# A change to a kernel

A Trainium2 kernel in raw Bass. Each change is traced through the code before it is run; then its result is given, and at the end why.

## The inputs

From the reference program:

~~~python
kernel_name = 'mk_decoder_preln_d1_seqx_r8_d85b9a'
~~~

The reference program's inputs, by name, type and shape:

~~~text
x: float32 [16, 56, 128]
ctx_1024: float32 [16, 1500, 128]
fside_BxS2_0: float32 [16, 1500]
L0_attn_qkv_w: float32 [384, 128]
L0_attn_qkv_b: float32 [384]
L0_attn_proj_w: float32 [128, 128]
L0_attn_proj_b: float32 [128]
L0_xattn_Wq: float32 [128, 128]
L0_xattn_Wk: float32 [128, 128]
L0_xattn_Wv: float32 [128, 128]
L0_xattn_Wo: float32 [128, 128]
L0_ffn_Wg: float32 [128, 32]
L0_ffn_W1: float32 [32, 128, 64]
L0_ffn_W2: float32 [32, 64, 128]
L0_ffn_W3: float32 [32, 128, 64]
L0_ffn_Ws1: float32 [128, 128]
L0_ffn_Ws2: float32 [128, 128]
L0_ffn_Ws3: float32 [128, 128]
~~~

## The kernel

This version passes the check below. Parts that the changes do not touch are left out, as marked.

~~~python
from contextlib import ExitStack
import numpy as np
import concourse.bass as bass
from concourse import mybir
from concourse.alu_op_type import AluOpType as ALU
F32 = mybir.dt.float32
F16 = mybir.dt.float16
U32 = mybir.dt.uint32
ACT = mybir.ActivationFunctionType
AX = mybir.AxisListType
B, S, D, H = 16, 56, 128, 16
HD = D // H
NKEY, KT = 1500, 12
KP = NKEY // KT
T = B * S
TT = T // 128
# ... lines 17 to 25 left out
CAP = 4 * T * TOPK // NE
# ... lines 27 to 30 left out
EPS = 1e-5
HALF = T // 2
NFIRST, NREST = 4, 4 * (G - 1)
PARTS = [((0, 4), (4, B)), ((0, 4), (4, B // 2), (B // 2, B))]
# ... lines 35 to 60 stand in the diff
    return isinstance(r, int) and 3 * r + c < EARLY
def self_uses(j):
    return [u for u, lag in (("tr", 3), ("sel", 2)) if 0 <= j - lag < B] + ["out"] * (j == OUT_STEP)
def self_index(r, c, use):
    j = 2 * r + c if isinstance(r, int) else c
    n = sum(len(self_uses(k)) for k in range(j)) + self_uses(j).index(use)
# ... lines 67 to 71 left out
def build(nc, x_d, ctx_d, bias_d, qkv_w, qkv_b, proj_w, proj_b, wq, wk, wv, wo,
          wg, w1, w2, w3, ws1, ws2, ws3, out_d):
    with ExitStack() as stack:
        sb = lambda n, s, d: stack.enter_context(nc.sbuf_tensor(n, s, d))
        sem = lambda n: stack.enter_context(nc.semaphore(n))
        ident = sb("ident", [128, 128], F32)
        identh = sb("identh", [128, 128], F16)
# ... lines 79 to 82 left out
        zero = sb("zero", [128, 1, 1], F32)
        ones_h = sb("ones_h", [128, 128], F16)
        before = sb("before", [128, 128], F16)
        pairsel = sb("pairsel", [64, NP, 2, HE], F16)
# ... lines 87 to 89 left out
        wt1 = sb("wt1", [128, 8, 128], F16)
        wt2 = sb("wt2", [128, 8, 128], F16)
        wk3 = sb("wk3", [128, 2, G, 3, 32], F16)
# ... lines 93 to 95 left out
        bv = sb("bv", [S, D], F32)
        bp = sb("bp", [128, D], F32)
        xs = sb("xs", [128, TT, D], F32)
        xn = sb("xn", [128, TT, D], F32)
# ... lines 100 to 103 left out
        xt1 = sb("xt1", [128, T], F16)
        xt2 = sb("xt2", [128, T], F16)
        q1 = sb("q1", [128, T], F16)
        q2 = sb("q2", [128, T], F16)
        attn = sb("attn", [128, T], F32)
        qs = sb("qs", [SELF_ROWS, B, H, S], F16)
        late = sb("late", [128, 2, T], F32)
        qd = [late[:].rearrange("p a t -> p (a t)").bitcast(F16).rearrange("p (b h q) -> p b h q", b=B, h=HG),
              sb("qd2", [128, B, HG, S], F16)[:]]
        xt32, yt = late[:, 0], late[:, 1]
        qsb = [sb(f"qsb{n}", [128, H, S], F16) for n in range(3)]
# ... lines 115 to 122 stand in the diff
        bh = sb("bh", [KP, B, KT], F16)
        bh32 = sb("bh32", [KP, B, KT], F32)
        bres = sb("bres", [KP, B, KT], F32)
        brow = sb("brow", [KT, B, KP], F16)
# ... lines 127 to 129 left out
        mrow = sb("mrow", [8, 112], F16)
        mself = sb("mself", [112, B, 8], F32)
        mrow_self = sb("mrow_self", [128, 112], F16)
        osb = sb("osb", [128, 224], F32)
        rec = sb("rec", [S, 4, 4], F32)
        tok = sb("tok", [128, D], F32)
        flat = lambda t, d, n, o=0: t[:].rearrange("p a b -> p (a b)").bitcast(d)[:, o:o + n]
        wf = [flat(ks[1], F32, 384, 384 * n).rearrange("p (a b) -> p a b", a=3) for n in range(NW)]
        wh = [flat(ks[2], F16, 768, 2048 + 768 * n).rearrange("p (h a b) -> p h a b", h=2, a=3) for n in range(NW)]
        u1_sb = [flat(v[1], F16, HALF, 2 * HALF * 2 + HALF * n) for n in range(2)]
        u2_sb = [flat(v[2], F16, HALF, 2 * HALF * 2 + HALF * n) for n in range(2)]
# ... lines 141 to 143 left out
        logit = flat(ctx[1], F32, 224).rearrange("p (j e) -> p j e", e=NE)
        prob = flat(ctx[1], F32, 224, 224).rearrange("p (j e) -> p j e", e=NE)
        chosen = flat(ctx[1], F32, 224, 448).rearrange("p (j e) -> p j e", e=NE)
        gate = flat(ctx[1], F32, 224, 672).rearrange("p (j e) -> p j e", e=NE)
        eq = flat(ctx[2], F32, 896).rearrange("p (j k e) -> p j k e", j=TT, k=TOPK)
        top8 = flat(ctx[2], F32, 56, 896).rearrange("p (j k) -> p j k", k=8)
        idx8 = flat(ctx[2], U32, 56, 960).rearrange("p (j k) -> p j k", k=8)
        idxf = flat(ctx[2], F32, 56, 1024).rearrange("p (j k) -> p j k", k=8)
        rmax = flat(ctx[2], F32, TT, 1088)
        rsum = flat(ctx[2], F32, TT, 1096)
        rrec = flat(ctx[2], F32, TT, 1104)
        chosen_h = flat(ks[2], F16, 224).rearrange("p (j e) -> p j e", e=NE)
        gpair = flat(ks[2], F16, 448, 256).rearrange("p (j e) -> p j e", e=64)
        gt = flat(ks[2], F16, T, 1024)[0:64]
        ps = stack.enter_context(nc.psum_tensor("ps", [128, 8, 512], F32))
# ... lines 159 to 198 left out
        mselfr_ok = sem("mselfr_ok")
        mself_row = sem("mself_row")
        st_done = sem("st_done")
        exp_done = sem("exp_done")
# ... lines 203 to 209 stand in the diff
        o_psum = sem("o_psum")
        xb_ok = sem("xb_ok")
        x_ok = sem("x_ok")
        bias_step = sem("bias_step")
        bt_psum = sem("bt_psum")
        brow_ok = sem("brow_ok")
# ... lines 216 to 221 stand in the diff
        mrow_in = [sem(f"mrow_in{n}") for n in range(3)]
        mx_psum = sem("mx_psum")
        mx_read = sem("mx_read")
        mcol_ok = sem("mcol_ok")
# ... lines 226 to 251 left out
        X = ((0, 512), (512, T))
# ... lines 253 to 258 left out
        def use_filled(r, c, use):
            if early(r, c):
                return prep_psum, len(PREP) * (3 * r + c) + PREP.index(use) + 1
            return misc_done, batch_index(r, c, use) + 1
        def use_read(r, c, use):
# ... lines 264 to 269 stand in the diff
            return ps[:, ((6, 0, 1) if 3 * r + c == 2 else (6, 4, 5))[j], :]
        block = stack.enter_context(nc.Block())
        @block.sync
        def _(sp):
# ... lines 274 to 282 left out
            sp.dma_start(bv[:], row(qkv_b[256:384]).to_broadcast([S, D])).then_inc(b_loaded, 16)
            sp.dma_start(bp[:], row(proj_b).to_broadcast([128, D])).then_inc(b_loaded, 16)
            sp.dma_start(wg_sb[:], wg).then_inc(b_loaded, 16)
            sp.dma_start(bcol[:], bias_d.rearrange("b (p t) -> p b t", t=KT)).then_inc(bias_loaded, 16)
            def load_ctx(r, c):
                if not live(r, c):
                    return
                if not isinstance(r, int) or 3 * r + c >= 3:
                    sp.wait_ge(ch_ok, 3 * r + c - 2)
                else:
                    sp.wait_ge(ctx_clear, 1)
                sp.dma_start(ctx[c % 3][0:KP], ctx_d[3 * r + c].rearrange("(p t) d -> p t d", t=KT)
# ... lines 295 to 300 stand in the diff
                    a = 1
                sp.wait_ge(qd_ok[k], 5 * n + 5 if k < 2 else 5)
                for g in range(G):
                    for row0, part in ((0, 0), (32, 0), (64, 1)):
                        sp.dma_start(qs[row0:row0 + 32, a:z, HG * g:HG * g + HG, :],
                                     qd[part][32 * g:32 * g + 32, a:z]).then_inc(qs_ok[k], 16)
            def key_stacks(r, c):
                n, b = c % 3, 3 * r + c
                for g in range(G):
                    sp.dma_start(ks[n][96:97, g, :].rearrange("o (t k) -> o t k", t=KT),
                                 brow[:, bass.ds(b, 1), :]).then_inc((rest_ok if g else first_ok)[n], 16)
                sp.wait_ge(*use_read(r, c, "K2"))
                for g in range(G):
                    for row0, part in ((0, 0), (32, 1), (64, 0)):
                        sp.dma_start(ks[n][row0:row0 + 32, g, :], k12[32 * g:32 * g + 32, part, :]
                                     ).then_inc((rest_ok if g else first_ok)[n], 16)
            def load_queries(r, c):
# ... lines 318 to 320 left out
                else:
                    sp.wait_ge(qs_ok[1], 2 * 12 * 16)
                    sp.wait_ge(qs_ok[2], 12 * 16)
# ... lines 324 to 338 stand in the diff
                for row0, part in ((0, 0), (32, 0), (64, 1)):
                    sp.dma_start(qsb[0][row0:row0 + 32, HG * g:HG * g + HG, :],
                                 qd[part][32 * g:32 * g + 32, 0]).then_inc(q0_ok[g], 16)
            query_stacks(1, 0)
            load_queries(0, 1)
            sp.wait_ge(st_done, B)
# ... lines 345 to 355 stand in the diff
                    sp.dma_start(qsb[(c + 1) % 3][97:98].rearrange("o (k h) q -> o k (h q)", k=8), mrow[:]
                                 ).then_inc(mrow_in[(c + 1) % 3], 16)
            iteration(0, -1)
# ... lines 359 to 365 stand in the diff
                iteration(4, c)
            def load_experts(n, a, b_, c_):
                for k, w in enumerate((a, b_, c_)):
# ... lines 369 to 371 left out
            sp.wait_ge(st_done, B + KT * (B - 2))
# ... lines 373 to 382 left out
            with sp.Fori(1, NP // NW, 1) as r:
# ... lines 384 to 393 left out
        def _(pool):
# ... lines 395 to 401 left out
            memset(zero[:], 0.0)
# ... lines 403 to 406 left out
            nc.gpsimd.tensor_copy(identh[:], ident[:]).then_inc(ident_ok, 1)
# ... lines 408 to 412 left out
            for n in range(3):
                last = memset(ctx[n][96:128], 0.0)
# ... lines 415 to 420 left out
                                        ).then_inc(rstd_ok, 1)
            def split_ctx(r, c):
                if not live(r, c):
# ... lines 424 to 438 stand in the diff
            step(memset(ks[2][96:ROWS].rearrange("p g k -> p (g k)").bitcast(F32), TWO_BIGS))
            split_ctx(0, 0)
            pool.wait_ge(ch_ok, 1)
# ... lines 442 to 473 left out
            with pool.Fori(1, 4, 1) as r:
# ... lines 475 to 478 left out
            def split_experts(u, n, it):
# ... lines 480 to 482 left out
                nc.gpsimd.tensor_tensor(wh[n][:, 0], wf[n][:], zero[:].to_broadcast([128, 3, 128]), ALU.add
                                        ).then_inc(wh_step, 1)
                pool.wait_ge(wh_step, u + 1)
                nc.gpsimd.tensor_tensor(wh[n][:, 1], wf[n][:], wh[n][:, 0], ALU.subtract
                                        ).then_inc(wh_ok, 1)
            rstd_of(2, 0)
            pool.wait_ge(st_done, B + KT * (B - 1))
# ... lines 490 to 492 left out
            with pool.Fori(1, NP // NW, 1) as r:
# ... lines 494 to 497 left out
        def _(pe):
            mm, tr = nc.tensor.matmul, nc.tensor.transpose
            pe.wait_ge(ident_ok, 1)
            pe.wait_ge(w_loaded, 6 * 16)
            for half in range(2):
                for n in range(4):
                    last = tr(ps[:, half, 128 * n:128 * n + 128], wnat[:, 4 * half + n], ident[:])
                last.then_inc(wt_psum, 1)
            def transpose_norm(n, half, bank, done):
                a, z = X[half]
                pe.wait_ge(xn_ok, TT * n + z // 128)
                for j in range(a // 128, z // 128):
                    last = tr(ps[:, bank, 128 * j - a:128 * j - a + 128], xn[:, j], ident[:])
                last.then_inc(done, 1)
            def project(weight, half, bank, done):
                cols = slice(HALF * half, HALF * half + HALF)
                split_matmul(ps[:, bank, 0:HALF], wt1[:, weight], wt2[:, weight],
                             xt1[:, cols], xt2[:, cols]).then_inc(done, 1)
            def out_project(n, half, out, done):
                a, z = X[half]
                for j in range(a // 128, z // 128):
# ... lines 519 to 542 stand in the diff
            def value_project(r, c, j):
                if early(r, c):
                    pe.wait_ge(*use_read(r, c, f"K{j}"))
                else:
# ... lines 547 to 556 stand in the diff
            pe.wait_ge(xt2_ok, 2)
            for half in range(2):
                project(SELF_W, half, 4 + half, q_psum)
            pe.wait_ge(b_loaded, 5 * 16)
# ... lines 561 to 574 left out
            def self_maxima(r):
                for k in range(4):
# ... lines 577 to 579 left out
                    for pair in range(8):
                        last = mm(ps[0:112, k, S * pair:S * pair + S],
                                  qs[0:96, bass.ds(b, 1), 2 * pair:2 * pair + 2, :].rearrange("p o h q -> p (o h q)"),
                                  kself[0:96, pair // 2, bass.ds(S * b, S)], start=True, stop=True)
# ... lines 584 to 590 stand in the diff
            for b in range(B):
# ... lines 592 to 610 stand in the diff
            pe.wait_ge(prep_read["V"], 6)
            def times_v(vt, pt, keys, first, last_):
                for quad in range(4):
                    mm(obank[32 * quad:32 * quad + 27, 0:168], vt[0:keys, 27 * quad:27 * quad + 27],
# ... lines 615 to 620 left out
            def pick_heads():
# ... lines 622 to 624 left out
                last.then_inc(misc_done, 1)
            def self_step(r, c):
                j, k = 2 * r + c, c % 2
                if self_live(r, c):
# ... lines 629 to 639 left out
                    mm(mbank[k][0:S, 0:D], xt1[:, tokens], wt1[:, SELF_W + 2], start=True, stop=False)
                    mm(mbank[k][0:S, 0:D], xt1[:, tokens], wt2[:, SELF_W + 2], start=False, stop=False)
                    mm(mbank[k][0:S, 0:D], xt2[:, tokens], wt1[:, SELF_W + 2], start=False, stop=True
                       ).then_inc(vself_psum, 1)
                if self_live(r, c - 3):
                    pe.wait_ge(misc_read, self_index(r, c, "tr"))
                    tr(misc[:, 0:128], tok[:], ident[:]).then_inc(misc_done, 1)
                if self_live(r, c - 1):
# ... lines 648 to 651 left out
                    times_v(v[2][:, 1 - k], p[1 - k], KP, True, True)
                if self_live(r, c - 2):
                    pe.wait_ge(misc_read, self_index(r, c, "sel"))
                    pe.wait_ge(o_read, j - 1)
                    pick_heads()
                if isinstance(r, int) and j == OUT_STEP:
                    pe.wait_ge(misc_read, self_index(r, c, "out"))
                    out_project(0, 0, misc, misc_done)
# ... lines 660 to 669 left out
            with pe.Fori(0, 5, 1) as r:
# ... lines 671 to 674 left out
            def router_logits(half, bank):
                a, z = TILES[half]
                pe.wait_ge(xt1_ok, 5 + half)
                for j in range(a, z):
                    last = mm(bank[:, NE * (j - a):NE * (j - a) + NE], xt32[:, 128 * j:128 * j + 128], wg_sb[:],
                              start=True, stop=True)
                return last
# ... lines 682 to 688 stand in the diff
                b, n = 3 * r + c + off, (c + off) % 3
                pair, part = k // 3, k % 3
                if isinstance(r, int) and b == 0 and k % 6 == 0:
                    pe.wait_ge(q0_ok[k // 6], 48)
                elif k == 0:
# ... lines 694 to 700 left out
                mm(mbank[k % 2][0:112, 0:CH], qsb[n][0:ROWS - 1, 2 * pair:2 * pair + 2].rearrange("p h q -> p (h q)"),
                   ks[n][0:ROWS - 1, pair // 2, CH * part:CH * part + CH], start=True, stop=True).then_inc(mx_psum, 1)
            def pv_tile(r, c, t):
                tile = B + KT * (3 * r + c) + t
                pe.wait_ge(exp_done, tile + 1)
                if t == 0:
# ... lines 707 to 720 stand in the diff
                        if tail(r, c, use) == "out":
                            out_project(1, 0, misc, misc_done)
                        if tail(r, c, use) == "norm":
                            transpose_norm(2, 0, 6, misc_done)
                        if tail(r, c, use) == "logits":
                            router_logits(0, misc).then_inc(misc_done, 1)
                        if use == "sel":
                            pe.wait_ge(o_read, B + 3 * r + c)
                            pick_heads()
                        elif use == "tr":
                            tr(misc[:, 0:128], tok[:], ident[:]).then_inc(misc_done, 1)
                        elif use == "mt":
                            pe.wait_ge(mcol_ok, 3 * r + c + 2)
                            tr(misc[0:8, 0:112], mcol[:], ident[0:112, 0:112]).then_inc(misc_done, 1)
                    if live(r, c):
                        if s == 0:
                            pe.wait_ge(mrow_in[c % 3], 16 * (r + c // 3 + 1))
                        pe.wait_ge(exp_done, B + KT * (3 * r + c) + s - 1)
                        for g in range(G):
                            last = mm(sbank[s % 2][0:KP, g // 2, 224 * (g % 2):224 * (g % 2) + 224],
                                      ks[c % 3][0:ROWS, g, KP * s:KP * s + KP],
# ... lines 742 to 745 left out
                    if live(r, c + off0):
                        max_chunk(r, c, off0, k0)
                    if s == 0 and live(r, c - 1):
                        pv_tile(r, c - 1, KT - 1)
                    if s > 0 and live(r, c):
                        pv_tile(r, c, s - 1)
                    if live(r, c + off1):
# ... lines 753 to 759 stand in the diff
            pe.wait_ge(prep_read["V"], 9)
            iteration(0, -1)
            pe.wait_ge(q2_ok, 4)
            iteration(0, 0)
            with pe.Fori(0, 4, 1) as r:
# ... lines 765 to 768 left out
            pe.wait_ge(misc_read, misc_index(4, 4, "tr") + 1)
# ... lines 770 to 772 left out
            def hidden(u, n, half, part):
                cols = slice(HALF * half, HALF * half + HALF)
                if part == 0 and not (isinstance(u, int) and u == 0):
                    pe.wait_ge(u_ok, 2 * u + half - 1)
                if part == 0 and half == 0:
                    pe.wait_ge(wh_ok, u + 1)
                return split_matmul(hb[half][part], wh[n][:, 0, part], wh[n][:, 1, part], xt1[:, cols], xt2[:, cols])
# ... lines 780 to 813 left out
            for j in range(TT):
                last = tr(ps[0:64, 5, :].bitcast(F16)[:, 128 * j:128 * j + 128], gpair[:, j], identh[:])
# ... lines 816 to 827 left out
            with pe.Fori(1, NP // NW, 1) as r:
# ... lines 829 to 833 left out
            for half, (a, z) in enumerate(OUT_TILES):
                pe.wait_ge(yt_ok, half + 1)
                for j in range(a, z):
                    last = tr(ps[:, half, 128 * (j - a):128 * (j - a) + 128], yt[:, 128 * j:128 * j + 128], ident[:])
                last.then_inc(yt_psum, 1)
        @block.scalar
        def _(act):
            A = nc.scalar.activation
            for half in range(2):
                act.wait_ge(wt_psum, half + 1)
                src = ps[:, half, :].rearrange("p (n e) -> p n e", n=4)
                if half == 0:
                    A(wk3[:, 0], src[:, SELF_W + 1].rearrange("p (g a c) -> p g a c", g=G, a=1).to_broadcast([128, G, 3, 32]),
# ... lines 847 to 849 left out
            def norm_out(n, half, bank, done, count):
                a, z = X[half]
                act.wait_ge(done, count)
                if n == 2:
                    A(xt32[:, a:z], ps[:, bank, 0:z - a], ACT.Copy)
                A(xt1[:, a:z], ps[:, bank, 0:z - a], ACT.Copy).then_inc(xt1_ok, 1)
# ... lines 856 to 882 left out
            def take_keys(r, c, j):
                act.wait_ge(*use_filled(r, c, f"K{j}"))
# ... lines 885 to 888 left out
                A(k12[:, 0, CH * j:CH * j + CH], use_bank(r, c, j)[:, 0:CH], ACT.Copy).then_inc(k1_ok, 1)
            def take_values(r, c, j):
                act.wait_ge(*use_filled(r, c, f"V{j}"))
                A(v[c % 3][0:KP, 4 * j:4 * j + 4, :].rearrange("p t (h e) -> p t h e", h=H)[:, :, :, 0:HD],
# ... lines 893 to 899 stand in the diff
                last = A(brow[:, 4 * k:4 * k + 4, :],
# ... lines 901 to 911 stand in the diff
                if self_live(r, c):
                    act.wait_ge(st_done, j + 1)
                    if not (isinstance(r, int) and j < 2):
# ... lines 915 to 917 left out
                if self_live(r, c - 3):
                    act.wait_ge(misc_done, self_index(r, c, "tr") + 1)
                    A(attn[:, bass.ds(S * (j - 3), S)], misc[:, 0:S], ACT.Copy).then_inc(misc_read, 1)
                if self_live(r, c - 1):
                    act.wait_ge(pv_done, j)
                    if self_live(r, c - 2):
                        act.wait_ge(misc_done, self_index(r, c, "sel") + 1)
# ... lines 925 to 934 left out
            for c in (0, 1, 2):
                self_step(0, c)
            with act.Fori(0, 5, 1) as r:
                for c in (3, 4):
# ... lines 939 to 949 stand in the diff
                i = 3 * r + c
                for s in range(KT):
                    use = MISC[s]
                    if used(r, c, use):
                        if tail(r, c, use) == "norm":
                            norm_out(2, 0, 6, misc_done, misc_index(r, c, use) + 1)
                        elif use[0] in "KV":
                            take[use[0]](r, c + 2, int(use[1]))
                        elif use == "tr":
                            act.wait_ge(misc_done, misc_index(r, c, use) + 1)
                            A(attn[:, bass.ds(S * (i - 1), S)], misc[:, 0:S], ACT.Copy).then_inc(misc_read, 1)
                        elif use == "mt":
                            act.wait_ge(misc_done, misc_index(r, c, use) + 1)
                            A(mrow[:], misc[0:8, 0:112], ACT.Copy, scale=1.0 / BIG).then_inc(misc_read, 1)
                    if live(r, c):
                        tile = B + KT * i + s
                        act.wait_ge(st_done, tile + 1)
                        act.wait_ge(pv_done, tile - 1)
                        A(p[s % 2][0:KP].rearrange("p (a c) -> p a c", a=2), sbank[s % 2][0:KP, :, 0:448],
                          ACT.Exp, scale=SCALE,
                          bias=bres[:, bass.ds(i, 1), s:s + 1].rearrange("p o t -> p (o t)")).then_inc(exp_done, 1)
                    if s == 0 and live(r, c - 1):
# ... lines 972 to 978 stand in the diff
            iteration(0, -1)
            second_queries(1, 2)
            iteration(0, 0)
            with act.Fori(0, 4, 1) as r:
# ... lines 983 to 1008 left out
            with act.Fori(2, NP + 1, 1) as u:
# ... lines 1010 to 1018 left out
        def _(dve):
# ... lines 1020 to 1032 left out
            def norm_apply(n, half):
                dve.wait_ge(rstd_ok, 2 * n + half + 1)
                for j in range(*TILES[half]):
                    V.tensor_scalar(xn[:, j], xs[:, j], mv[:, j, 0:1], rstd[:, j:j + 1],
                                    ALU.subtract, ALU.mult).then_inc(xn_ok, 1)
            def norm_out(n, half, bank, done):
                a, z = X[half]
                dve.wait_ge(xt1_ok, 2 * n + half + 1)
                V.tensor_tensor(xt2[:, a:z], ps[:, bank, 0:z - a], xt1[:, a:z], ALU.subtract).then_inc(done, 1)
            def first_queries(n, k):
# ... lines 1043 to 1048 left out
                V.tensor_tensor(qd[0][:, a:z],
                                q1[:].rearrange("p (b o q) -> p b o q", b=B, o=1)[:, a:z].to_broadcast(shape),
                                headmask[:].rearrange("p (a h b) -> p a h b", a=1, b=1).to_broadcast(shape),
                                ALU.mult).then_inc(qd_ok[k], 1)
            def add_to_x(tiles, bank, done):
                a, z = tiles
                V.tensor_tensor(xs[:, a:z], xs[:, a:z],
                                bank[:, 0:128 * (z - a)].rearrange("p (j d) -> p j d", d=D), ALU.add
# ... lines 1057 to 1060 left out
            for half in range(2):
                norm_apply(0, half)
            dve.wait_ge(grp_ok, 1)
            V.tensor_reduce(headmask[:], grp[:].rearrange("p g h -> p h g"), axis=AX.X, op=ALU.add).then_inc(mask_ok, 1)
            for half in range(2):
                dve.wait_ge(wt1_ok, half + 1)
                if half == 0:
                    V.tensor_tensor(wk3[:, 1], ps[:, 0, 128:256].rearrange("p (g a c) -> p g a c", g=G, a=1)
                                    .to_broadcast([128, G, 3, 32]), wk3[:, 0], ALU.subtract)
                V.tensor_tensor(wt2[:, 4 * half:4 * half + 4], ps[:, half, :].rearrange("p (n e) -> p n e", n=4),
                                wt1[:, 4 * half:4 * half + 4], ALU.subtract).then_inc(wt2_ok, 1)
# ... lines 1072 to 1078 left out
            V.scalar_tensor_tensor(bres[:].rearrange("p b t -> p (b t)"), bh32[:].rearrange("p b t -> p (b t)"),
                                   -BIG / SQ, bcol[:].rearrange("p b t -> p (b t)"), ALU.mult, ALU.add
                                   ).then_inc(bias_step, 1)
            dve.wait_ge(b_loaded, 5 * 16)
            for half in range(2):
                cols = slice(HALF * half, HALF * half + HALF)
                dve.wait_ge(q1_ok, half + 1)
                V.scalar_tensor_tensor(q2[:, cols], ps[:, 4 + half, 0:HALF], bq[:, 0:1], q1[:, cols],
                                       ALU.add, ALU.subtract).then_inc(q2_ok, 1)
            dve.wait_ge(mask_ok, 1)
            first_queries(0, 0)
            for u in range(2 * G):
                g, cols = u // 2, slice(HALF * (u % 2), HALF * (u % 2) + HALF)
                dve.wait_ge(ks1_ok, u + 1)
# ... lines 1093 to 1108 stand in the diff
                    dve.wait_ge(mself_psum, b + 1)
                    V.tensor_reduce(mself[:, bass.ds(b, 1), :].rearrange("p o k -> p (o k)"),
                                    ps[0:112, k, 0:8 * S].rearrange("p (k s) -> p k s", k=8),
                                    axis=AX.X, op=ALU.max, negate=True).then_inc(mself_ok, 1)
# ... lines 1113 to 1126 stand in the diff
            def normalize(batches):
                part = misc[0:S, 0:144].rearrange("p (k a e) -> p k a e", k=4, a=4)
                V.reciprocal(rec[:], part[:, :, :, HD]).then_inc(norm_step, 1)
                dve.wait_ge(norm_step, batches + 1)
                V.tensor_tensor(tok[0:S, 0:96].rearrange("p (a k e) -> p k a e", a=4, k=3), part[:, 0:3, :, 0:HD],
                                rec[:, 0:3, :].rearrange("p k (a o) -> p k a o", o=1).to_broadcast([S, 3, 4, HD]),
                                ALU.mult)
                V.tensor_tensor(tok[0:S, 96:128].rearrange("p (a e) -> p a e", a=4), part[:, 3, :, 0:HD],
                                rec[:, 3, :].rearrange("p (a o) -> p a o", o=1).to_broadcast([S, 4, HD]),
                                ALU.mult).then_inc(misc_read, 1)
            def self_step(r, c):
                j, k = 2 * r + c, c % 2
                if self_live(r, c):
# ... lines 1140 to 1142 left out
                    V.tensor_tensor(v[2][0:S, k].rearrange("p (h e) -> p h e", h=H)[:, :, 0:HD],
                                    mbank[k][0:S, 0:D].rearrange("p (h e) -> p h e", h=H),
                                    bv[:].rearrange("p (h e) -> p h e", h=H), ALU.add).then_inc(vself_ok, 1)
                if self_live(r, c - 2):
                    dve.wait_ge(misc_done, self_index(r, c, "sel") + 1)
                    normalize(j - 2)
                if isinstance(r, int) and j == OUT_STEP:
                    dve.wait_ge(xb_ok, 1)
                    dve.wait_ge(misc_done, self_index(r, c, "out") + 1)
                    add_to_x(TILES[0], misc, misc_read)
                    dve.wait_ge(misc_read, self_index(r, c, "out") + 1)
                    norm_stats(1, 0)
                if isinstance(r, int) and j == OUT_STEP + 1:
                    norm_apply(1, 0)
                if isinstance(r, int) and j == OUT_STEP + 3:
                    norm_out(1, 0, 4, xt2_ok)
                if isinstance(r, int) and j == OUT_STEP + 4:
                    dve.wait_ge(q1_ok, 3)
                    V.tensor_tensor(q2[:, 0:HALF], ps[:, 5, 0:HALF], q1[:, 0:HALF], ALU.subtract).then_inc(q2_ok, 1)
# ... lines 1162 to 1168 left out
            with dve.Fori(0, 5, 1) as r:
                for c in (3, 4):
                    self_step(r, c)
            for c in range(3, 9):
                self_step(5, c)
            dve.wait_ge(o_psum, 1)
# ... lines 1175 to 1184 stand in the diff
                steps[0] += 1
                ins.then_inc(rt_step, 1)
                dve.wait_ge(rt_step, steps[0])
            def shifted_logits(half, bank, done, count):
                j = slice(*TILES[half])
                n = j.stop - j.start
                lg = bank[:, 0:n * NE].rearrange("p (j e) -> p j e", e=NE)
                step(V.tensor_reduce(rmax[:, j], lg, axis=AX.X, op=ALU.max))
                V.tensor_tensor(logit[:, j], lg, rmax[:, j].rearrange("p (j o) -> p j o", o=1).to_broadcast([128, n, NE]),
                                ALU.subtract).then_inc(done, 1)
                dve.wait_ge(done, count)
            def route(half, part):
                j = slice(*TILES[half])
                n = j.stop - j.start
                if part == 1:
                    dve.wait_ge(rt_exp, half + 1)
                    step(V.tensor_reduce(rsum[:, j], prob[:, j], axis=AX.X, op=ALU.add))
                    step(V.reciprocal(rrec[:, j], rsum[:, j]))
                    step(V.tensor_tensor(prob[:, j], prob[:, j],
                                         rrec[:, j].rearrange("p (j o) -> p j o", o=1).to_broadcast([128, n, NE]), ALU.mult))
                if part == 2:
# ... lines 1206 to 1212 left out
                if part == 3:
                    step(V.tensor_tensor(eq[:, j],
                                         idxf[:, j, 0:TOPK].rearrange("p j (k o) -> p j k o", o=1).to_broadcast([128, n, TOPK, NE]),
                                         expert_no[:].rearrange("p (a b e) -> p a b e", a=1, b=1).to_broadcast([128, n, TOPK, NE]),
                                         ALU.is_equal))
                if part == 4:
                    step(V.tensor_reduce(chosen[:, j], eq[:, j].rearrange("p j k e -> p j e k"), axis=AX.X, op=ALU.add))
                    V.tensor_copy(chosen_h[:, j], chosen[:, j])
                    step(V.tensor_tensor(gate[:, j], prob[:, j], chosen[:, j], ALU.mult))
            def iteration(r, c):
                i = 3 * r + c
                for s in range(KT):
                    use = MISC[s]
                    if used(r, c, use):
                        if tail(r, c, use) == "out":
                            dve.wait_ge(misc_done, misc_index(r, c, use) + 1)
                            add_to_x(TILES[0], misc, misc_read)
                            dve.wait_ge(misc_read, misc_index(r, c, use) + 1)
                            norm_stats(2, 0)
                        elif tail(r, c, use) == "norm":
                            norm_out(2, 0, 6, misc_read)
                        elif tail(r, c, use) == "logits":
# ... lines 1235 to 1241 stand in the diff
                            normalize(B + i - 1)
                    if isinstance(r, int) and i == -1 and s == 9:
                        dve.wait_ge(q1_ok, 4)
                        V.tensor_tensor(q2[:, HALF:T], ps[:, 3, 0:HALF], q1[:, HALF:T], ALU.subtract).then_inc(q2_ok, 1)
                    if isinstance(r, int) and i == B - 2 and s == 3:
                        norm_apply(2, 0)
                    if isinstance(r, int) and i == B - 1 and s in (4, 5, 7, 8):
                        route(0, (4, 5, 7, 8).index(s) + 1)
                    for off, k in chunks(s):
                        if not live(r, c + off):
# ... lines 1252 to 1266 left out
            with dve.Fori(0, 4, 1) as r:
# ... lines 1268 to 1275 left out
            norm_apply(2, 1)
# ... lines 1277 to 1281 left out
            def second_part(u, half):
                dve.wait_ge(u1_ok, 2 * u + half + 1)
                V.tensor_tensor(u2_sb[half], u_sb[half], u1_sb[half], ALU.subtract).then_inc(u2_ok, 1)
# ... lines 1285 to 1299 left out
            step(V.tensor_tensor(gpair[:, :, NE:64], gate, gpair[:, :, 0:NE], ALU.subtract))
            dve.wait_ge(gt_psum, 1)
            V.tensor_copy(gt, ps[0:64, 5, :].bitcast(F16)[:, 0:T]).then_inc(gt_ok, 1)
# ... lines 1303 to 1313 left out
            with dve.Fori(1, NP, 1) as u:
# ... lines 1315 to 1324 left out
def kernel(**inputs):
# ... lines 1326 to 1335 left out
    out = nc.dram_tensor("out", (B, S, D), _mybir.dt.float32, kind="ExternalOutput").ap()
    (x, ctx, bias, qkv_w, qkv_b, proj_w, proj_b, wq, wk, wv, wo, wg, w1, w2, w3, ws1, ws2, ws3) = args
    build(nc, x, ctx, bias, qkv_w, qkv_b, proj_w, proj_b, wq, wk, wv, wo, wg, w1, w2, w3, ws1, ws2, ws3, out)
    r = _run(nc, [arrays], core_ids=[0])
    return r.results[0]["out"]
~~~

## The check

Each version is built for the chip and then run in the instruction-level simulator with its race detector on. The run must end, and the outputs must be finite and agree with the reference within bounds. A version can fail by a data race, a semaphore race, a deadlock, NaN or inf, wrong values, a read of memory that it has not written, or a refusal by the build. The simulator fills memory that was never written with NaN and refuses most reads of bytes that still belong to an earlier tile.

## Change 1, to the kernel above

~~~diff
--- before.py
+++ after.py
@@ -35,26 +35,29 @@
 SELF_ROWS = 97
 EARLY = 3
 OUT_STEP = 13
-PREP = ["T0", "T1", "T2", "K0", "K1", "K2", "V0", "V1", "V2"]
-MISC = ["T0", "K0", "T1", "K1", "T2", "K2", "sel", "V0", "V1", "V2", "mt", "tr"]
-TAIL = {(B - 2, "T0"): "out", (B - 2, "K2"): "norm", (B - 1, "T0"): "logits"}
-OFFSET = {"T": 2, "K": 2, "V": 2, "s": -1, "t": -1, "m": 1}
+PREP = ["K0", "K1", "K2", "V0", "V1", "V2"]
+MISC = ["", "K0", "", "K1", "", "K2", "sel", "V0", "V1", "V2", "mt", "tr"]
+USES = sum(bool(u) for u in MISC)
+TAIL = {(B - 2, "K0"): "out", (B - 2, "K2"): "norm", (B - 1, "K0"): "logits"}
+OFFSET = {"K": 2, "V": 2, "s": -1, "t": -1, "m": 1}
 BEFORE_LOOP = 2 * B + 1
 def live(r, c):
     return not isinstance(r, int) or 0 <= 3 * r + c < B
 def prep_live(r, c):
     return not isinstance(r, int) or EARLY <= 3 * r + c < B
 def used(r, c, use):
-    return (prep_live if use[0] in "TKV" else live)(r, c + OFFSET[use[0]]) or tail(r, c, use) is not None
+    if not use:
+        return False
+    return (prep_live if use[0] in "KV" else live)(r, c + OFFSET[use[0]]) or tail(r, c, use) is not None
 def tail(r, c, use):
     return TAIL.get((3 * r + c, use)) if isinstance(r, int) else None
 def misc_index(r, c, use):
     if not isinstance(r, int) and c < 1:
-        return misc_index(r, c + 3, use) - 3 * len(MISC)
+        return misc_index(r, c + 3, use) - 3 * USES
     i = 3 * r + c if isinstance(r, int) else c
     n = BEFORE_LOOP + sum(used(0, j, u) for j in range(-2, i) for u in MISC)
     n += [u for u in MISC if used(0, i, u)].index(use)
-    return n if isinstance(r, int) else n + 3 * len(MISC) * r
+    return n if isinstance(r, int) else n + 3 * USES * r
 def batch_index(r, c, use):
     return misc_index(r, c - 2, use)
 def early(r, c):
@@ -115,8 +118,8 @@
         ks = [sb(f"ks{n}", [128, G, NKEY], F16) for n in range(3)]
         kself = ks[2][:, :, 0:T]
         ctx = [sb(f"ctx{n}", [128, KT, D], F32) for n in range(3)]
-        ch = [sb(f"ch{n}", [128, 2, KT, D], F16) for n in range(3)]
-        ct = sb("ct", [128, 2, KT, 128], F16)
+        ch = sb("ch", [128, 2, KT, D], F16)
+        ct = [sb(f"ct{n}", [128, 2, KT, 128], F16) for n in range(3)]
         k12 = sb("k12", [128, 2, NKEY], F16)
         v = [sb(f"v{n}", [128, KT, VW], F32) for n in range(3)]
         bcol = sb("bcol", [KP, B, KT], F32)
@@ -203,7 +206,7 @@
         pv_done = sem("pv_done")
         o_read = sem("o_read")
         prep_psum = sem("prep_psum")
-        prep_read = {u: sem(f"prep_read{u}") for u in "TKV"}
+        prep_read = {u: sem(f"prep_read{u}") for u in "KV"}
         misc_done = sem("misc_done")
         misc_read = sem("misc_read")
         norm_step = sem("norm_step")
@@ -216,6 +219,7 @@
         ctx_loaded = [sem(f"ctx_loaded{n}") for n in range(3)]
         ch_step = sem("ch_step")
         ch_ok = sem("ch_ok")
+        ct_ok = [sem(f"ct_ok{n}") for n in range(3)]
         k1_ok = sem("k1_ok")
         first_ok = [sem(f"first_ok{n}") for n in range(3)]
         rest_ok = [sem(f"rest_ok{n}") for n in range(3)]
@@ -264,6 +268,8 @@
             if early(r, c):
                 return prep_read[use[0]], 3 * (3 * r + c) + int(use[1]) + 1
             return misc_read, batch_index(r, c, use) + 1
+        def ct_landed(r, c):
+            return ct_ok[c % 3], 16 * (r + c // 3 + 1)
         def use_bank(r, c, j):
             if not early(r, c):
                 return misc
@@ -295,6 +301,19 @@
                              ).then_inc(ctx_loaded[c % 3], 16)
             for c in range(3):
                 load_ctx(0, c)
+            def transpose_ctx(r, c):
+                if not live(r, c):
+                    return
+                n, b = c % 3, 3 * r + c
+                sp.wait_ge(ch_ok, b + 1)
+                if not isinstance(r, int) or b > 0:
+                    sp.wait_ge(*ct_landed(r, c - 1))
+                if isinstance(r, int) and 3 <= b < 3 + EARLY:
+                    sp.wait_ge(*use_filled(r, c - 3, "V2"))
+                elif not isinstance(r, int) or b >= 3:
+                    sp.wait_ge(misc_done, misc_index(r, c - 3, "K0"))
+                sp.dma_start_transpose(out=ct[n][:].rearrange("p a t k -> p (a t) k"),
+                                       in_=ch[:].rearrange("p a t d -> p (a t d)")).then_inc(ct_ok[n], 16)
             def query_stacks(n, k):
                 a, z = PARTS[n][k]
                 if n and k == 0:
@@ -324,15 +343,18 @@
                 sp.dma_start(qsb[n][0:96], qs[0:96, bass.ds(b, 1)].rearrange("p o h q -> p (o h) q")
                              ).then_inc(qsb_ok[n], 16)
             query_stacks(0, 0)
+            transpose_ctx(0, 0)
             query_stacks(0, 1)
             sp.wait_ge(brow_ok, 1)
             sp.wait_ge(big_ok, 1)
             key_stacks(0, 0)
             load_ctx(0, 3)
+            transpose_ctx(0, 1)
             sp.wait_ge(mselfr_ok, 1)
             sp.dma_start(qs[96:97].rearrange("o b (k h) q -> o (b k) (h q)", k=8), mrow_self[:]
                          ).then_inc(mself_row, 16)
             key_stacks(0, 1)
+            transpose_ctx(0, 2)
             sp.wait_ge(st_done, B // 2)
             sp.wait_ge(qd_ok[0], 10)
             for g in range(G):
@@ -345,11 +367,14 @@
             key_stacks(0, 2)
             load_queries(0, 2)
             def iteration(r, c):
-                if not isinstance(r, int) or 3 * r + c >= 1:
-                    load_ctx(r, c + 3)
+                if not isinstance(r, int) or 3 * r + c >= 0:
+                    load_ctx(r, c + 4)
                 if prep_live(r, c + 2):
                     sp.wait_ge(st_done, B + KT * (3 * r + c))
                     load_queries(r, c + 2)
+                if not isinstance(r, int) or 3 * r + c >= 0:
+                    transpose_ctx(r, c + 3)
+                if prep_live(r, c + 2):
                     key_stacks(r, c + 2)
                 if live(r, c + 1):
                     sp.wait_ge(misc_read, misc_index(r, c, "mt") + 1)
@@ -359,7 +384,7 @@
             query_stacks(1, 1)
             query_stacks(1, 2)
             iteration(0, 0)
-            with sp.Fori(0, 4, 1) as r:
+            for r in range(4):
                 for c in (1, 2, 3):
                     iteration(r, c)
             for c in (1, 2, 3, 4):
@@ -424,15 +449,12 @@
                     return
                 n, b = c % 3, 3 * r + c
                 pool.wait_ge(ctx_loaded[n], 16 * (r + c // 3 + 1))
-                if not isinstance(r, int) or b >= 3:
-                    if isinstance(r, int):
-                        pool.wait_ge(*use_filled(r, c - 3, "T2"))
-                    else:
-                        pool.wait_ge(misc_done, misc_index(r, c - 4, "T0"))
-                nc.gpsimd.tensor_tensor(ch[n][:, 0], ctx[n][:], zero[:].to_broadcast([128, KT, D]), ALU.add
+                if not isinstance(r, int) or b > 0:
+                    pool.wait_ge(*ct_landed(r, c - 1))
+                nc.gpsimd.tensor_tensor(ch[:, 0], ctx[n][:], zero[:].to_broadcast([128, KT, D]), ALU.add
                                         ).then_inc(ch_step, 1)
                 pool.wait_ge(ch_step, b + 1)
-                nc.gpsimd.tensor_tensor(ch[n][:, 1], ctx[n][:], ch[n][:, 0], ALU.subtract).then_inc(ch_ok, 1)
+                nc.gpsimd.tensor_tensor(ch[:, 1], ctx[n][:], ch[:, 0], ALU.subtract).then_inc(ch_ok, 1)
             rstd_of(0, 0)
             rstd_of(0, 1)
             pool.wait_ge(rstd_ok, 2)
@@ -519,24 +541,14 @@
                     last = mm(out[:, 128 * j - a:128 * j - a + 128], attn[:, 128 * j:128 * j + 128],
                               wt32[:, n], start=True, stop=True)
                 last.then_inc(done, 1)
-            def ctx_transpose(r, c, j):
+            def key_project(r, c, j):
                 if not early(r, c):
-                    pe.wait_ge(misc_read, batch_index(r, c, f"T{j}"))
+                    pe.wait_ge(misc_read, batch_index(r, c, f"K{j}"))
                 elif 3 * r + c:
                     pe.wait_ge(*use_read(r, c - 1, f"V{j}"))
-                pe.wait_ge(ch_ok, 3 * r + c + 1)
-                bank = use_bank(r, c, j).bitcast(F16)
-                for part in range(2):
-                    for t in range(4):
-                        o = 512 * part + 128 * t
-                        last = tr(bank[:, o:o + 128], ch[c % 3][:, part, 4 * j + t], identh[:])
-                last.then_inc(use_filled(r, c, "T0")[0], 1)
-            def key_project(r, c, j):
-                if early(r, c):
-                    pe.wait_ge(*use_read(r, c, f"T{j}"))
-                else:
-                    pe.wait_ge(misc_read, batch_index(r, c, f"K{j}"))
-                c1, c2 = ct[:, 0, 4 * j:4 * j + 4, 0:KP], ct[:, 1, 4 * j:4 * j + 4, 0:KP]
+                if j == 0:
+                    pe.wait_ge(*ct_landed(r, c))
+                c1, c2 = ct[c % 3][:, 0, 4 * j:4 * j + 4, 0:KP], ct[c % 3][:, 1, 4 * j:4 * j + 4, 0:KP]
                 out = use_bank(r, c, j)[:, 0:CH].rearrange("p (t k) -> p t k", t=4)
                 split_matmul(out, wt1[:, CROSS_W + 1], wt2[:, CROSS_W + 1], c1, c2
                              ).then_inc(use_filled(r, c, "K0")[0], 1)
@@ -547,10 +559,10 @@
                     pe.wait_ge(misc_read, batch_index(r, c, f"V{j}"))
                 for t in range(4):
                     last = split_matmul(use_bank(r, c, j)[0:KP, 128 * t:128 * t + 128],
-                                        ct[:, 0, 4 * j + t, 0:KP], ct[:, 1, 4 * j + t, 0:KP],
+                                        ct[c % 3][:, 0, 4 * j + t, 0:KP], ct[c % 3][:, 1, 4 * j + t, 0:KP],
                                         wt1[:, CROSS_W + 2], wt2[:, CROSS_W + 2])
                 last.then_inc(use_filled(r, c, "V0")[0], 1)
-            prepare = {"T": ctx_transpose, "K": key_project, "V": value_project}
+            prepare = {"K": key_project, "V": value_project}
             for half in range(2):
                 transpose_norm(0, half, 2 + half, xt_psum)
             pe.wait_ge(wt2_ok, 2)
@@ -584,7 +596,7 @@
                     last.then_inc(mself_psum, 1)
             pe.wait_ge(q2_ok, 2)
             pe.wait_ge(ks2_ok, 6)
-            for use in PREP[0:6]:
+            for use in PREP[0:3]:
                 prepare[use[0]](0, 0, int(use[1]))
             pe.wait_ge(bias_step, 2)
             pe.wait_ge(ks2_ok, 8)
@@ -592,19 +604,17 @@
                 last = tr(ps[0:KT, (2, 3, 0, 7)[b // 4], 128 * (b % 4):128 * (b % 4) + KP],
                           bh32[:, b], ident[0:KP, 0:KP])
             last.then_inc(bt_psum, 1)
-            for use in PREP[6:]:
+            for use in PREP[3:]:
                 prepare[use[0]](0, 0, int(use[1]))
             pe.wait_ge(brow_ok, 1)
             pe.wait_ge(qs_ok[0], 12 * 16)
             self_maxima(0)
-            for use in PREP[0:3]:
-                prepare[use[0]](0, 1, int(use[1]))
             pe.wait_ge(qs_ok[1], 12 * 16)
             with pe.Fori(1, B // 4, 1) as r:
                 self_maxima(r)
             pe.wait_ge(mself_ok, B)
             tr(ps[:, 0, 0:112], mself[:].rearrange("p b k -> p (b k)"), ident[0:112, 0:112]).then_inc(mselft_psum, 1)
-            for use in PREP[3:]:
+            for use in PREP:
                 prepare[use[0]](0, 1, int(use[1]))
             pe.wait_ge(mselfr_ok, 1)
             pe.wait_ge(mself_row, 16)
@@ -682,7 +692,7 @@
             pe.wait_ge(misc_read, BEFORE_LOOP)
             out_project(0, 1, ps[:, 0], o_psum)
             pe.wait_ge(x_ok, 1)
-            for use in PREP[0:6]:
+            for use in PREP[0:3]:
                 prepare[use[0]](0, 2, int(use[1]))
             pe.wait_ge(q2_ok, 3)
             def max_chunk(r, c, off, k):
@@ -707,14 +717,14 @@
                     if isinstance(r, int):
                         pe.wait_ge(*use_read(r, c, "V2"))
                     else:
-                        pe.wait_ge(misc_read, misc_index(r, c, "T0"))
+                        pe.wait_ge(misc_read, misc_index(r, c, "K0"))
                     pe.wait_ge(o_read, B + 3 * r + c)
                 times_v(v[c % 3][:, t], p[t % 2], KP, t == 0, t == KT - 1)
             def iteration(r, c):
                 for s in range(KT):
                     use = MISC[s]
                     if used(r, c, use):
-                        if use[0] in "TKV" and not tail(r, c, use):
+                        if use[0] in "KV" and not tail(r, c, use):
                             prepare[use[0]](r, c + 2, int(use[1]))
                         else:
                             pe.wait_ge(misc_read, misc_index(r, c, use))
@@ -753,7 +763,7 @@
                         max_chunk(r, c, off1, k1)
             iteration(0, -2)
             transpose_norm(1, 1, 2, xt_psum)
-            for use in PREP[6:]:
+            for use in PREP[3:]:
                 prepare[use[0]](0, 2, int(use[1]))
             pe.wait_ge(xt2_ok, 4)
             project(CROSS_W, 1, 3, q_psum)
@@ -893,7 +903,7 @@
                   use_bank(r, c, j)[0:KP, :].rearrange("p (t h e) -> p t h e", t=4, h=H), ACT.Copy
                   ).then_inc(use_read(r, c, "V0")[0], 1)
             take = {"K": take_keys, "V": take_values}
-            for use in PREP[3:6]:
+            for use in PREP[0:3]:
                 take[use[0]](0, 0, int(use[1]))
             act.wait_ge(bt_psum, 1)
             for k, bank in enumerate((2, 3, 0, 7)):
@@ -901,11 +911,11 @@
                          ps[0:KT, bank, :].rearrange("p (b k) -> p b k", b=4)[:, :, 0:KP], ACT.Copy)
             last.then_inc(brow_ok, 1)
             act.wait_ge(ones_ok, 1)
-            for use in PREP[6:]:
+            for use in PREP[3:]:
                 take[use[0]](0, 0, int(use[1]))
             act.wait_ge(mselft_psum, 1)
             A(mrow_self[:], ps[:, 0, 0:112], ACT.Copy, scale=1.0 / BIG).then_inc(mselfr_ok, 1)
-            for use in PREP[3:]:
+            for use in PREP:
                 take[use[0]](0, 1, int(use[1]))
             def self_step(r, c):
                 j, k = 2 * r + c, c % 2
@@ -939,11 +949,11 @@
                     self_step(r, c)
             for c in range(3, 9):
                 self_step(5, c)
-            for use in PREP[3:6]:
+            for use in PREP[0:3]:
                 take[use[0]](0, 2, int(use[1]))
             norm_out(1, 1, 2, xt_psum, 4)
             act.wait_ge(pv_done, B)
-            for use in PREP[6:]:
+            for use in PREP[3:]:
                 take[use[0]](0, 2, int(use[1]))
             act.wait_ge(bias_step, 3)
             def iteration(r, c):
@@ -972,7 +982,7 @@
                         act.wait_ge(pv_done, B + KT * i)
                         A(osb[:], obank[:, 0:224], ACT.Copy).then_inc(o_read, 1)
                     if s == 3 and isinstance(r, int) and i == B - 1:
-                        act.wait_ge(misc_read, misc_index(r, c, "T0") + 1)
+                        act.wait_ge(misc_read, misc_index(r, c, "K0") + 1)
                         A(prob[:, 0:4], logit[:, 0:4], ACT.Exp).then_inc(rt_exp, 1)
             act.wait_ge(q_psum, 4)
             A(q1[:, HALF:T], ps[:, 3, 0:HALF], ACT.Copy).then_inc(q1_ok, 1)
@@ -1093,16 +1103,11 @@
                 V.scalar_tensor_tensor(kself[32:64, g, cols], ps[32:64, (1, 6, 7, 0)[u % 4], 0:HALF], bk[32:64, g:g + 1],
                                        kself[32:64, g, cols], ALU.add, ALU.subtract).then_inc(ks2_ok, 1)
             first_queries(0, 1)
-            def take_ctx(r, c, j):
-                dve.wait_ge(*use_filled(r, c, f"T{j}"))
-                V.tensor_copy(ct[:, :, 4 * j:4 * j + 4, :],
-                              use_bank(r, c, j).bitcast(F16).rearrange("p (a t k) -> p a t k", a=2, t=4)
-                              ).then_inc(use_read(r, c, "T0")[0], 1)
             def take_keys(r, c, j):
                 dve.wait_ge(k1_ok, 3 * (3 * r + c) + j + 1)
                 V.tensor_tensor(k12[:, 1, CH * j:CH * j + CH], use_bank(r, c, j)[:, 0:CH],
                                 k12[:, 0, CH * j:CH * j + CH], ALU.subtract).then_inc(use_read(r, c, "K0")[0], 1)
-            take = {"T": take_ctx, "K": take_keys}
+            take = {"K": take_keys}
             def self_maxima(r):
                 for k in range(4):
                     b = 4 * r + k
@@ -1113,14 +1118,12 @@
             for n in range(2):
                 V.memset(p[n][:], 0.0)
             V.memset(tok[:], 0.0).then_inc(clear_ok, 1)
-            for use in PREP[0:6]:
+            for use in PREP[0:3]:
                 take[use[0]](0, 0, int(use[1]))
             self_maxima(0)
-            for use in PREP[0:3]:
-                take[use[0]](0, 1, int(use[1]))
             with dve.Fori(1, B // 4, 1) as r:
                 self_maxima(r)
-            for use in PREP[3:6]:
+            for use in PREP[0:3]:
                 take[use[0]](0, 1, int(use[1]))
             V.tensor_tensor(xs[:], xs[:], bp[:].rearrange("p (o d) -> p o d", o=1).to_broadcast([128, TT, D]),
                             ALU.add).then_inc(xb_ok, 1)
@@ -1175,10 +1178,8 @@
             add_to_x(TILES[1], ps[:, 0], x_ok)
             dve.wait_ge(x_ok, 1)
             norm_stats(1, 1)
+            norm_apply(1, 1)
             for use in PREP[0:3]:
-                take[use[0]](0, 2, int(use[1]))
-            norm_apply(1, 1)
-            for use in PREP[3:6]:
                 take[use[0]](0, 2, int(use[1]))
             steps = [0]
             def step(ins):
@@ -1235,7 +1236,7 @@
                             dve.wait_ge(st_done, B + KT * i)
                             dve.wait_ge(misc_done, misc_index(r, c, use) + 1)
                             shifted_logits(0, misc, misc_read, misc_index(r, c, use) + 1)
-                        elif use[0] in "TK":
+                        elif use[0] == "K":
                             take[use[0]](r, c + 2, int(use[1]))
                         elif use == "sel":
                             dve.wait_ge(misc_done, misc_index(r, c, use) + 1)
~~~

### Trace

1. Hunks in order.
- Names: `PREP` has 6 entries, `MISC` has blanks at slots 0, 2 and 4, `USES` is 10. `TAIL` moves "out" and "logits" from T0 to K0. `misc_index` uses `3 * USES`.
- SBUF: `ch` goes from three buffers to one, `ct` from one to three.
- Semaphores: `prep_read` loses T, and `ct_ok[3]` with `ct_landed` are new.
- SP: `transpose_ctx`, its placements, `load_ctx(r, c + 4)`, and the SP loop unrolled.
- Pool: `split_ctx` waits on `ct_landed`.
- PE: `ctx_transpose` is gone and `key_project` waits on `ct_landed`. Slices of `PREP` move, and `pv_tile` uses K0.
- ACT: slices, and one `misc_index` name.
- DVE: `take_ctx` is gone, with slices and the order of `norm_apply(1, 1)`.

2. Space. One `ch` buffer is 2·12·128·2 = 6144 bytes per partition. Before, there were three `ch` and one `ct`; after, one `ch` and three `ct`. The total is 24576 bytes both times.

3. Is the transpose operand legal? `ch` is F16 with 128 partitions, the target is SBUF, and the issuer is SP. The Trainium skill's DMA page asks for 2-byte data, a partition count that is a multiple of 16, an SBUF destination and an HWDGE issuer, and all four hold. `split_ctx` writes all 128 rows of both parts, and rows 96–127 of `ctx` were cleared by `memset(ctx[n][96:128], 0.0)`, so no unwritten row is read. Only SP transposes, so there is one stream. The block order of `out` as `p (a t) k` fits `ct[:, a, t, k]`, but the Trainium skill does not say how a multi-block transpose is laid out.

4. Can `ch` be overwritten early? Split b waits `ct_landed(r, c - 1)`. For b=1 that is `ct_ok[0]` ≥ 16; for b=3 (r=0, c=3), `ct_ok[2]` ≥ 16·(0+0+1); for b=15 (r=3, c=6), `ct_ok[2]` ≥ 80, the fifth landing there (2, 5, 8, 11, 14). Transpose b waits `ch_ok` ≥ b+1. The two alternate strictly.

5. Can `ct[n]` be overwritten while PE reads it? For b=3..5, `use_filled(r, c - 3, "V2")` is `prep_psum` ≥ 6(b−3)+6, and PE increments that semaphore six times per early batch. For b=6 the wait is `misc_done` ≥ the number of uses before K0 of iteration 3; batch 3's V2 ran in iteration 1. For b=15 it covers iterations up to 11, and batch 12's V2 ran in iteration 10. These waits order the overwrite after the reads.

6. SP cycle at steady state? Iteration i loads batch i+4 after `ch_ok` ≥ i+2, then waits for `st_done` ≥ 16+12i, then transposes batch i+3. That needs split i+3, whose context was loaded at SP iteration i−1 and whose previous transpose was issued there too. PE needs `ct` of i+3 only in iteration i+1. Batch 3 is loaded before the loop, and batch 15 is loaded at i=11 and transposed at i=12. No cycle is found here.

7. Startup. SP issues transpose 0 after `query_stacks(0, 0)`, which waits on `qd_ok[0]`, which depends on `grp_ok`. Whether Pool signals `grp_ok` before its second split lies in left-out lines 402–412 or 442–473. As for `rstd_of(1, …)`, the passing code loaded batch 4 only at SP iteration 1, behind work that needs norm 1, so those calls must precede split 4 already. Split 3 now needs transpose 2, which follows `key_stacks(0, 1)` and does not need norm 1.

8. Early PSUM banks. Batch 0's K uses banks 6, 4, 5 after `q2_ok` 2 and `ks2_ok` 6, as the old T did. Batches 1 and 2 wait for the previous batch's V reads. Batch 2's bank 0 is also guarded by `x_ok`.

9. Indices. Iterations 1..12 use all ten names: K and V need 3 ≤ i+2 < 16, and sel, mt and tr are live. Thus `3 * USES` = 30 per loop trip agrees. At i=14, K0 ("out"), K2 ("norm"), sel, mt and tr are used; at i=15, K0 ("logits") is among the uses.

10. Does every engine treat the K0 tails properly? PE tests `use[0] in "KV" and not tail(r, c, use)`, so it runs `out_project(1, 0, misc, misc_done)`. DVE tests `tail(...) == "out"`, "norm" and "logits" before its K branch. ACT reads: `if tail(r, c, use) == "norm":` … `elif use[0] in "KV": take[use[0]](r, c + 2, int(use[1]))`. There the only tail excluded is "norm". With T0 the old tails fell through since "T" is not in "KV". With K0 they no longer do.

11. Following i=14 (r=4, c=2), slot s=1. `used` is true by its tail. ACT calls `take_keys(4, 4, 0)`, a batch 16 that does not exist. It waits `misc_done` ≥ `misc_index(4, 2, "K0") + 1`, which `out_project` satisfies, then runs `A(k12[:, 0, 0:CH], misc[:, 0:CH])`. DVE waits on that same `misc_done` count, then `add_to_x(TILES[0], misc, misc_read)` reads the same bank over all four quadrants. For a genuine K, DVE waits `k1_ok` first; `add_to_x` has no such wait. So ACT and DVE read one bank with nothing between them. The Trainium skill's PSUM page says that a ScalarE read together with a VectorE read on one bank and quadrant raises `PSUM_COLLISION`.

12. Does PE's next write also race with that ACT read? Before slot 5, PE at s=4 has waited for the exp of s=2, which ACT issues after the slot 1 copy. That pair is ordered through ACT's queue, so the conflict is the pair of reads.

13. At i=15, ACT calls `take_keys(4, 5, 0)` for batch 17 beside `shifted_logits`, which gives the same conflict again. Left-out lines 885–888 sit between the wait and the copy. If they wait for batch 16's key stacks, which SP never sends (`prep_live` fails at 16), ACT would stop there. That is unseen, and it comes one iteration later.

14. Weighing. The buffer rotation and the counts hold. The fault is ACT's unguarded K branch, which the moved tails now enter at iterations 14 and 15. First met is the unordered ACT and DVE access of the `misc` bank at i=14; a hang at i=15 is the second possibility. The forecast is a race reported as a PSUM bank conflict.

Verdict before the run: it fails with a data race (chance of passing: 12 in 100).

### Result

The version failed with a data race.

~~~text
PsumBankConflict: PSUM bank conflict (core 0): Activation READ(ps) and the earlier DVE READ(ps) both use PSUM bank 6, partitions 0-31, and nothing orders them: the earlier instruction is DVE instruction #632 and engine Activation is only synchronized with DVE instructions through #629.
Prior Instruction I-6377 : DVE TensorTensor wait:S[misc_done]>=153 out=[dt.float32@xs_set:[[896, 128], [1, 512]]] in=[dt.float32@xs_set:[[896, 128], [1, 512]], dt.float32@ps_set+3072:[[4096, 128], [1, 512]]] op=AluOpType.add  update:S[misc_read]++1
Current Instruction I-5352 : ACT Activation wait:S[rest_ok0]>=1152 out=[dt.float16@k12_set:[[3000, 128], [1, 500]]] in=[dt.float32@ps_set+3072:[[4096, 128], [1, 500]], 0, 1, 0] func=ActivationFunctionType.Copy  update:S[k1_ok]++1
~~~

## Trying a fix

Steps 10 and 11 found this. ACT instruction I-5352 is the `k12` copy of `take_keys(4, 4, 0)`, with its `k1_ok` increment; DVE I-6377, waiting for `misc_done` 153, is `add_to_x`. Both read bank 6. ACT's `"KV"` branch must exclude tails, as PE's does; this also covers "logits".

~~~diff
--- before.py
+++ after.py
@@ -964,5 +964,5 @@
                         if tail(r, c, use) == "norm":
                             norm_out(2, 0, 6, misc_done, misc_index(r, c, use) + 1)
-                        elif use[0] in "KV":
+                        elif use[0] in "KV" and not tail(r, c, use):
                             take[use[0]](r, c + 2, int(use[1]))
                         elif use == "tr":
~~~

ACT now skips K0 at iterations 14 and 15, so the read of `misc` and the surplus `k1_ok` increments vanish; its "norm" branch stays first. DVE alone reads these banks and raises `misc_read` once, so the counts still agree. No space changes. What remains are the last two iterations, not yet run to their end, and the block layout of the transpose, which only the output comparison can settle. A pass is more likely than not. Chance of passing: 77 in 100.

The patched version passed the check.

The pass confirms in the simulator that excluding tails from ACT's K branch ends the conflict and that the last iterations finish with accepted outputs; the patched version was not run on a chip. This is a cure: a copy for a batch that does not exist is gone. No wait is added, and no overlap or part of the change is given up. The same line covers "logits"; no other printed place needs mending.

## Why change 1 failed

The Trainium skill's PSUM page gives the deciding rule: two engines on one bank and quadrant need ordering, reads against reads included.

In the starting kernel "out" and "logits" were on `T0`, which `"KV"` does not contain, so ACT fell through without a tail test.

The page measures wrong read data and an error status for such overlaps. On a chip the values read could be wrong when the two reads overlap; this kernel was not run on one.

The trace in hindsight. The forecast was right, by the true cause, in steps 10 and 11.

Step 1 is false: "`USES` is 10". `MISC` has 12 entries and three blanks, so it is 9. Step 9 is false: "all ten names" and "`3 * USES` = 30"; the values are nine and 27. The trip increments still agree, since 3·9 = 27.

Step 7 rested on left-out lines, and so did step 13's hang. The `rest_ok0` wait in the message makes a stop at i=15 on batch 16's stacks likely, but that was not run. ACT would then stop before the copy, so step 13's flat claim that the same conflict comes again is not borne out either. The patched version makes neither spurious call. Its pass also settles, in the simulator only, step 3's layout doubt and step 7's startup order.

To carry over. When a special case is moved to another use name, check every engine's dispatch on that name for a branch that now catches it, and recount the list that sets the index stride.
